# A change to a kernel

A Trainium2 kernel in raw Bass. Each change is traced through the code before it is run; then its result is given, and at the end why.

## The inputs

The reference program's inputs, by name, type and shape:

~~~text
x: float32 [4, 512, 512]
ctx_1024: float32 [4, 512, 256]
L0_xattn_in_proj_w: float32 [512, 256]
L0_xattn_conv_w: float32 [512, 4]
L0_xattn_conv_b: float32 [512]
L0_xattn_x_proj_w: float32 [48, 512]
L0_xattn_dt_proj_w: float32 [512, 16]
L0_xattn_dt_proj_b: float32 [512]
L0_xattn_A_log: float32 [512, 16]
L0_xattn_D: float32 [512]
L0_ffn_wa: float32 [512, 16]
L0_ffn_rg: float32 [16, 512, 256]
L0_ffn_rgb: float32 [16, 256]
L0_ffn_rw1: float32 [16, 512, 256]
L0_ffn_rb1: float32 [16, 256]
L0_ffn_rw2: float32 [16, 256, 512]
L0_ffn_rb2: float32 [16, 512]
L0_ffn_sg: float32 [2, 512, 256]
L0_ffn_sgb: float32 [2, 256]
L0_ffn_sw1: float32 [2, 512, 256]
L0_ffn_sb1: float32 [2, 256]
L0_ffn_sw2: float32 [2, 256, 512]
L0_ffn_sb2: float32 [2, 512]
~~~

## The kernel

This version passes the check below. Parts that the changes do not touch are left out, as marked.

~~~python
from contextlib import ExitStack
import concourse.bass as bass
from concourse import mybir
F32 = mybir.dt.float32
F32R = mybir.dt.float32r
I32 = mybir.dt.int32
U32 = mybir.dt.uint32
ALU = mybir.AluOpType
ACT = mybir.ActivationFunctionType
AX_X = mybir.AxisListType.X
P = 128
BANK = 512
B, L, D = 4, 512, 512
DM, DI, DS, DR, DC = 256, 512, 16, 16, 4
E, SH, F, TOPK = 16, 2, 256, 2
T = B * L
NT = T // P
LT = L // P
EC = DI // P
KC = D // P
MC = DM // P
FC = F // P
STEPS = B * DS
# ... lines 24 to 28 left out
XD = DR + 2 * DS
EPS = 1e-5
def kernel_body(nc, x, ctx_t, in_proj_t, conv_w, conv_b, x_proj_t, dt_proj_t, dt_b,
# ... lines 32 to 35 left out
    with ExitStack() as ctx:
        def sb(name, shape, dt=F32):
            return ctx.enter_context(nc.sbuf_tensor(name, shape, dt))
        def sem(name):
            return ctx.enter_context(nc.semaphore(name))
        ps = ctx.enter_context(nc.psum_tensor("ps", [P, 8, BANK], F32))
        r0 = sb("r0", [P, 10240])
        with ExitStack() as first:
            mem = first.enter_context(nc.sbuf_tensor("mem", [P, 3 * EC * T], F32))
            acc = first.enter_context(nc.sbuf_tensor("acc", [P, NT, DI], F32))
        split = sb("split", [P, 3 * EC * T])
        acc_again = sb("acc_again", [P, NT * DI])
        ru, rd, rt = (mem[:, i * EC * T:(i + 1) * EC * T] for i in range(3))
        split_u, split_d, split_t = (split[:, i * EC * T:(i + 1) * EC * T] for i in range(3))
        def view(region, start, *shape):
            n = 1
            for s in shape:
                n *= s
            v = region[:, start:start + n]
            if len(shape) == 2:
                v = v.rearrange("p (a b) -> p a b", b=shape[1])
            if len(shape) == 3:
                v = v.rearrange("p (a b c) -> p a b c", b=shape[1], c=shape[2])
            return v
# ... lines 60 to 69 stand in the diff
        one_e = view(r0, 4096, 2, EC, L)
        PROJ_BANK = DT_BANK = (0, 1, 4, 5)
        TURN_BANK = (6, 7, 2, 3)
        decay = view(r0, 0, 2, EC, L)
        state = view(r0, 4096, 2, EC, L)
        dbu_t = view(ru, 0, 2, LT, DI)
        cb = view(ru, 4096, CROWS, L)
# ... lines 77 to 83 left out
        Y_BANK = 4
        xb = (view(r0, 8192, LT, D), view(r0, 0, LT, D))
# ... lines 86 to 112 stand in the diff
        ident = sb("ident", [P, P])
        before = sb("before", [P, P])
        ones = sb("ones", [P, P])
        xproj_sb = sb("xproj_sb", [P, EC, XD])
# ... lines 117 to 119 left out
        dtb_sb = sb("dtb_sb", [P, EC])
        dskip_sb = sb("dskip_sb", [P, EC])
        nega = sb("nega", [P, EC, DS])
        bc = sb("bc", [P, NT, XD])
        wa_raw = sb("wa_raw", [P, KC, E])
        wa_rest = sb("wa_rest", [P, KC, E])
        wa_head = sb("wa_head", [P, KC, E])
        sbg_sb = sb("sbg_sb", [P, SH, FC])
        sb1_sb = sb("sb1_sb", [P, SH, FC])
        sb2_sb = sb("sb2_sb", [P, SH, D])
# ... lines 130 to 132 left out
        shift = sb("shift", [P, 4])
# ... lines 134 to 182 left out
        blk_load = sb("blk_load", [P, NBLK], I32)
        blk_slot = sb("blk_slot", [P, NBLK], I32)
# ... lines 185 to 196 stand in the diff
        ln2_stat ln2_aggr ln2_var ln2_rstd xn_ready xnt_ready xnt_copied base_xn base_ready logits_ready
        xn_even_stored xn_odd_stored b2s_made
        aff_ready top_made topf_made hot_made member_made rank_ready count_ready
        cnt_made nblk_made base_made place_made picked_made slotf_made slots_ready
# ... lines 201 to 207 stand in the diff
        S = {n: sem(n) for n in names}
        def tile(tensor, t):
            return tensor[:, bass.ds(t, 1)].rearrange("p o n -> p (o n)")
        def since(eng, semaphore, count):
            if not (isinstance(count, int) and count <= 0):
                eng.wait_ge(semaphore, count)
        def wait_apart(eng, semaphore, count):
            eng.wait_ge(semaphore, count)
            eng.sem_inc(S["waits_passed"], 1)
# ... lines 217 to 223 left out
        def _(sp):
# ... lines 225 to 235 left out
            sp.dma_start(wa_raw[:], wa).then_inc(s["loaded_shared"], 16)
            sp.dma_start(sbg_sb[:], s_bg).then_inc(s["loaded_shared"], 16)
            sp.dma_start(sb1_sb[:], s_b1).then_inc(s["loaded_shared"], 16)
            sp.dma_start(sb2_sb[:], s_b2.unsqueeze(0).to_broadcast([P, SH, D])).then_inc(s["loaded_shared"], 16)
            sp.wait_ge(s["u_ready"], NT)
            sp.dma_start(xb[0], x[0]).then_inc(s["x_even"], 16)
            for b in range(B):
                sp.wait_ge(s["xd_copied"], b + 1)
                sp.dma_start(cm_dram[b], x_dbl[DR + DS:XD, b]).then_inc(s["cm_stored"], 16)
            sp.wait_ge(s["cm_stored"], 16 * B)
            sp.wait_ge(s["dut_ready"], NT)
            for k in range(STEPS):
                if k >= CROWS:
                    sp.wait_ge(s["weighed_p"], pool_units(k - CROWS + 1))
# ... lines 250 to 262 stand in the diff
                    sp.wait_ge(s["gate_ready"], (b + 1) * EC)
                    sp.dma_start(xb[b % 2], x[b + 2]).then_inc(s["x_odd" if b % 2 else "x_even"], 16)
# ... lines 265 to 284 left out
                    wait_apart(sp, s["o_ready"], j - SLOTS + 1)
                load(down_w, r_down, "down", j, r)
# ... lines 287 to 302 stand in the diff
                for r in range(RING):
                    load_down(RING * jj + r, r)
# ... lines 305 to 310 left out
        def _(pool):
            s = S
            pool.memset(ident[:], 0.0).then_inc(s["consts_zeroed"], 1)
# ... lines 314 to 327 left out
            pool.dma_start(xn_dram[T:T + P, :], no_rows).then_inc(s["pad_stored"], 16)
            pool.dma_start(out[T:T + P, :], no_rows).then_inc(s["pad_stored"], 16)
# ... lines 330 to 332 left out
            pool.tensor_scalar(early_f[:], tok_f[:], float(T), 1.0, ALU.subtract, ALU.mult).then_inc(s["consts_made"], 1)
            pool.tensor_scalar(pad_f[:], tok_f[:, 0:1], float(T), 1.0, ALU.add, ALU.mult).then_inc(s["consts_made"], 1)
# ... lines 335 to 354 stand in the diff
                pool.tensor_tensor(rstd[:], var_eps[:], minus_half[:], ALU.pow).then_inc(s["ln1_rstd"], 1)
            less_lost(0)
# ... lines 357 to 362 left out
            pool.wait_ge(s["dut_copied_a"], NT // 4)
            pool.wait_ge(s["dut_copied_v"], NT // 4)
            pool.wait_ge(s["bc_copied"], B)
            def turned_product(k):
                t = (k // DS) * LT + LT - 1
                since(pool, s["dbu_ready"], EC * (k - 1))
                pool.tensor_scalar(dbu_t[:, k % 2, LT - 1], du_t[:, t], bc[:, t, DR + k % DS:DR + k % DS + 1],
                                   1.0, ALU.mult, ALU.mult).then_inc(s["dbut_made_p"], 1)
            def weigh(k):
                pool.wait_ge(s[f"cb_{k % CROWS}"], 16 * (k // CROWS + 1))
                for ec in on_pool(k):
# ... lines 374 to 379 stand in the diff
                if k == DS - 2:
                    pool.wait_ge(s["dut_copied_a"], NT // 2)
                    pool.wait_ge(s["dut_copied_v"], NT // 2)
# ... lines 383 to 390 stand in the diff
                pool.tensor_tensor(rstd2[:], var_eps2[:], minus_half[:], ALU.pow).then_inc(s["ln2_rstd"], 1)
            def base(b):
                for lt in range(LT):
                    t = b * LT + lt
                    pool.wait_ge(s["xn_ready"], t + 1)
# ... lines 396 to 415 stand in the diff
            rstd_second(2)
            base(2)
            rstd_second(3)
            base(3)
            def store_base(t):
                pool.wait_ge(s["so_added"], t + 1)
                pool.dma_start(out[t * P:(t + 1) * P, :], acc[:, t]).then_inc(s["early_stored" if t < NT // 2 else "late_stored"], 16)
# ... lines 423 to 459 left out
        def _(act):
# ... lines 461 to 467 left out
            def last_tap(i):
                act.wait_ge(s["proj_ready"], i + 1)
                since(act, s["u_ready"], i - 3)
                act.activation(conv[:, i % 4], ps[:, PROJ_BANK[i % 4]], ACT.Identity, bias=convb_sb[:, i % EC:i % EC + 1],
                               scale=convw_sb[:, i % EC, DC - 1:DC]).then_inc(s["conv_first"], 1)
            def silu(i):
                b, ec = i // EC, i % EC
                act.wait_ge(s["conv_done"], i + 1)
                act.activation(u[:, b, ec], conv[:, i % 4], ACT.Silu).then_inc(s["u_ready"], 1)
            def copy_x_dbl(b):
                act.wait_ge(s["xd_ready"], b + 1)
                act.copy(x_dbl[0:XD, b], ps[0:XD, 2]).then_inc(s["xd_copied"], 1)
            def copy_bc(b):
# ... lines 481 to 499 stand in the diff
                    last_tap(i + 1)
                silu(i)
# ... lines 502 to 504 left out
            def exponential(b):
                since(act, s["relu_less"], b - 1)
                for ec in range(EC):
                    act.wait_ge(s["dt_ready"], b * EC + ec + 1)
                    act.activation(e_abs[:, b % 2, ec], ps[:, DT_BANK[ec]], ACT.Abs,
                                   bias=dtb_sb[:, ec:ec + 1]).then_inc(s["abs_made"], 1)
                act.wait_ge(s["abs_made"], EC * (b + 1))
                act.activation(e_abs[:, b % 2], e_abs[:, b % 2], ACT.Exp, scale=-1.0).then_inc(s["exp_made"], 1)
# ... lines 513 to 533 left out
            act.wait_ge(s["cm_stored"], 16 * B)
            copy_du(3)
            act.wait_ge(s["nega_made"], 2)
            act.wait_ge(s["delta_ready"], B)
            def decays(k):
# ... lines 539 to 545 stand in the diff
                for lt in A_TILES:
# ... lines 547 to 552 stand in the diff
            for k in range(1, STEPS):
# ... lines 554 to 564 stand in the diff
                    t = b * LT + lt
                    act.wait_ge(s["xnt_ready"], t + 1)
                    if b >= 2:
                        act.wait_ge(s["sh_ready"], SH * FC * (b - 1))
                        act.wait_ge(s["scores_ready"], b - 1)
                    act.copy(one_pass(x_head[b % 2][:, :, lt * P:(lt + 1) * P]), ps[:, SIDE_BANK[lt]].rearrange(
                        "p (k n) -> p k n", n=P)).then_inc(s["xnt_copied"], 1)
            def gelu(i):
                q = i % (SH * FC)
                act.wait_ge(s["sh_ready"], i + 1)
                since(act, s["sy_ready"], i - 1)
                act.activation(sg[:, i % 2], ps[:, 2 * (i % 2)], ACT.Gelu,
                               bias=sbg_sb[:, q // FC, q % FC:q % FC + 1]).then_inc(s["sg_ready"], 1)
            def hidden_heads(i):
                q = i % (SH * FC)
                act.wait_ge(s["sy_ready"], i + 1)
                act.copy(one_pass(sy_head[:, q]), sy_raw[:, q]).then_inc(s["syh_made"], 1)
            def copy_scores(b):
                act.wait_ge(s["scores_ready"], b + 1)
                since(act, s["logits_ready"], LT * (b - 1))
                act.copy(scores[b % 2], ps[0:E, SIDE_BANK[1]]).then_inc(s["scores_copied"], 1)
            def copy_logits(first, last):
                act.wait_ge(s["logits_ready"], LT * (last + 1))
# ... lines 588 to 605 stand in the diff
            copy_scores(0)
            gelu(3)
# ... lines 608 to 676 left out
        def _(dve):
            s = S
            for i in range(NT):
                dve.wait_ge(s["conv_first"], i + 1)
                c, ec = conv[:, i % 4], i % EC
                for back in range(1, DC):
                    if back > 1:
                        dve.wait_ge(s["conv_tap"], (DC - 2) * i + back - 1)
                    dve.scalar_tensor_tensor(
                        out=c[:, back:L], in0=ps[:, PROJ_BANK[i % 4], 0:L - back],
                        scalar=convw_sb[:, ec, DC - 1 - back:DC - back], in1=c[:, back:L],
                        op0=ALU.mult, op1=ALU.add).then_inc(s["conv_done" if back == DC - 1 else "conv_tap"], 1)
# ... lines 689 to 698 stand in the diff
                                         op1=ALU.subtract).then_inc(s["lost_made"], 1)
# ... lines 700 to 709 stand in the diff
            def delta_u(b):
# ... lines 711 to 717 stand in the diff
                    dve.bn_stats(stats[:, ec], xb[b % 2][:, ec]).then_inc(s["ln1_stat"], 1)
                dve.wait_ge(s["ln1_stat"], EC * (b + 1))
# ... lines 720 to 722 left out
                since(dve, s["gate_ready"], EC * b)
                dve.tensor_scalar(var_eps[:], meanvar[:, :, 1], EPS, None, ALU.add).then_inc(s["ln1_var"], 1)
                dve.wait_ge(s["ln1_rstd"], b + 1)
                dve.scalar_tensor_tensor(out=shift[:], in0=meanvar[:, :, 0], scalar=-1.0, in1=rstd[:],
                                         op0=ALU.mult, op1=ALU.mult).then_inc(s["ln1_ready"], 1)
# ... lines 728 to 731 left out
                    dve.tensor_copy(du_t[:, t], ps[:, TURN_BANK[lt]]).then_inc(s["dut_copied_v"], 1)
# ... lines 733 to 750 left out
            copy_du(1)
            copy_du(2)
# ... lines 753 to 759 stand in the diff
                    since(dve, s["y_turned"], EC * (k - 2) + ec + 2)
                    dve.wait_ge(s["decay_ready"], EC * k + ec + 2)
                    dve.wait_ge(s["dbu_ready"], EC * k + ec + 2)
                    dve.tensor_tensor_scan(state[:, half, ec:ec + 2].rearrange("p e l -> p (e l)"),
                                           decay[:, half, ec:ec + 2].rearrange("p e l -> p (e l)"),
                                           ps[:, ec:ec + 2].rearrange("p e l -> p (e l)"), 0.0, ALU.mult,
                                           ALU.add).then_inc(s["state_ready"], 2)
            def weigh(k):
                dve.wait_ge(s[f"cb_{k % CROWS}"], 16 * (k // CROWS + 1))
# ... lines 769 to 779 stand in the diff
            for k in range(STEPS):
# ... lines 781 to 795 stand in the diff
                    dve.bn_stats(stats2[:, lt], acc[:, t]).then_inc(s["ln2_stat"], 1)
                    dve.wait_ge(s["ln2_stat"], t + 1)
                    dve.bn_aggr(meanvar2[:, lt], stats2[:, lt]).then_inc(s["ln2_aggr"], 1)
            def normed(b):
                dve.wait_ge(s["ln2_aggr"], LT * (b + 1))
                dve.tensor_scalar(var_eps2[:], meanvar2[:, :, 1], EPS, None, ALU.add).then_inc(s["ln2_var"], 1)
                dve.wait_ge(s["ln2_rstd"], b + 1)
                if b >= 2:
                    dve.wait_ge(s["xn_odd_stored" if b % 2 else "xn_even_stored"], 16 * LT * (b // 2))
                    dve.wait_ge(s["xnt_ready"], LT * (b - 1))
                    dve.wait_ge(s["base_xn"], LT * (b - 1))
                for lt in range(LT):
                    dve.tensor_scalar(xn[b % 2][:, lt], acc[:, b * LT + lt], meanvar2[:, lt, 0:1], rstd2[:, lt:lt + 1],
                                      ALU.subtract, ALU.mult).then_inc(s["xn_ready"], 1)
            def token_rests(b):
                for lt in range(LT):
                    t = b * LT + lt
                    dve.wait_ge(s["xnt_copied"], t + 1)
                    cols = slice(lt * P, (lt + 1) * P)
                    dve.tensor_tensor(one_pass(x_rest[b % 2][:, :, cols]), ps[:, SIDE_BANK[lt]].rearrange("p (k n) -> p k n", n=P),
                                      x_head[b % 2][:, :, cols], ALU.subtract).then_inc(s["xr_made"], 1)
# ... lines 817 to 819 left out
                dve.tensor_tensor(one_pass(sy_rest[:, q]), sy_raw[:, q], sy_head[:, q], ALU.subtract).then_inc(s["syr_made"], 1)
# ... lines 821 to 832 left out
                    dve.tensor_tensor(acc[:, t], ps[:, 6 + lt % 2], acc[:, t], ALU.add).then_inc(s["so_added"], 1)
# ... lines 834 to 941 left out
            every, early, late = range(LT), range(LT // 2), range(LT // 2, LT)
# ... lines 943 to 1040 left out
        def _(pe):
            s = S
            def project_in(b):
                pe.wait_ge(s[f"ctx_{b}"], 16)
                for ec in range(EC):
                    i = b * EC + ec
                    since(pe, s["conv_done"], i - 3)
                    for mc in range(MC):
                        mm = pe.matmul(ps[:, PROJ_BANK[i % 4]], inp_sb[:, mc, ec * P:(ec + 1) * P],
                                       ctx_sb[:, mc, b * L:(b + 1) * L], start=(mc == 0), stop=(mc == MC - 1))
                    mm.then_inc(s["proj_ready"], 1)
            def project_x(b):
                pe.wait_ge(s["u_ready"], EC * (b + 1))
                since(pe, s["xd_copied"], b)
                for ec in range(EC):
# ... lines 1056 to 1074 stand in the diff
                    since(pe, s["relu_made"], EC * (b - 1) + ec + 1)
                    pe.matmul(ps[:, DT_BANK[ec]], dtproj_sb[:, ec * P:(ec + 1) * P], x_dbl[0:DR, b],
                              start=True, stop=True).then_inc(s["dt_ready"], 1)
            def turn_du(b):
                if b < 2:
                    pe.wait_ge(s["du_made"], b + 1)
# ... lines 1081 to 1087 stand in the diff
                    since(pe, s["dut_copied_v" if lt % 2 else "dut_copied_a"], 2 * (b - 1) + lt // 2 + 1)
                    for ec in range(EC):
                        mm = pe.transpose(ps[:, TURN_BANK[lt], ec * P:(ec + 1) * P], u[:, b, ec, lt * P:(lt + 1) * P], ident[:])
                    mm.then_inc(s["dut_ready"], 1)
            pe.wait_ge(s["loaded_first"], 16 * 3)
            project_in(0)
            pe.wait_ge(s["loaded_scan"], 16 * 5)
            pe.wait_ge(s["consts_made"], 2)
            for b in range(1, B):
# ... lines 1097 to 1108 left out
            pe.wait_ge(s["dut_copied_a"], NT // 2)
            pe.wait_ge(s["dut_copied_v"], NT // 2)
            def products(k, ecs):
                pe.wait_ge(s["dbut_made_p"], k + 1)
                pe.wait_ge(s["dbut_made_a"], len(A_TILES) * (k + 1))
                for ec in ecs:
                    since(pe, s["state_ready"], EC * (k - 1) + ec + 1)
# ... lines 1116 to 1145 stand in the diff
                since(pe, s["logits_copied"], b - 1)
# ... lines 1147 to 1156 stand in the diff
                    pe.wait_ge(s["scores_copied"], b)
                for lt in range(LT):
                    pe.wait_ge(s["xn_ready"], b * LT + lt + 1)
                    for kc in range(KC):
                        mm = pe.transpose(ps[:, SIDE_BANK[lt], kc * P:(kc + 1) * P], xn[b % 2][:, lt, kc * P:(kc + 1) * P], ident[:])
                    mm.then_inc(s["xnt_ready"], 1)
            def split_product(to, operands, first=True, last=True):
                n = len(operands)
                for i, (l_head, l_rest, r_head, r_rest) in enumerate(operands):
                    pe.matmul(to, one_pass(l_head), one_pass(r_head), start=(first and i == 0), stop=False)
                    pe.matmul(to, one_pass(l_head), one_pass(r_rest), start=False, stop=False)
                    mm = pe.matmul(to, one_pass(l_rest), one_pass(r_head), start=False,
                                   stop=(last and i == n - 1))
                return mm
            def logits(b):
                pe.wait_ge(s["xr_made"], LT * (b + 1))
                if b + 1 < B:
                    pe.wait_ge(s["gated"], LT * (b + 2))
                split_product(ps[0:E, SIDE_BANK[1]],
                              [(wa_head[:, kc], wa_rest[:, kc], x_head[b % 2][:, kc], x_rest[b % 2][:, kc])
                               for kc in range(KC)]).then_inc(s["scores_ready"], 1)
            def turn_logits(b):
                pe.wait_ge(s["scores_copied"], b + 1)
                if b == 2:
                    pe.wait_ge(s["xr_made"], LT * B)
                for lt in range(LT):
                    t = b * LT + lt
                    pe.transpose(ps[:, SIDE_BANK[0], t * E:(t + 1) * E], scores[b % 2][:, lt * P:(lt + 1) * P],
                                 ident[0:E, 0:E]).then_inc(s["logits_ready"], 1)
# ... lines 1186 to 1192 stand in the diff
                    col = part * F + fc * P
                    mm = split_product(ps[:, 2 * (i % 2) + part],
                                       [(sup_head[:, e, kc, col:col + P], sup_rest[:, e, kc, col:col + P],
                                         x_head[b % 2][:, kc], x_rest[b % 2][:, kc]) for kc in range(KC)])
# ... lines 1197 to 1203 stand in the diff
                for lt in tiles:
                    t = b * LT + lt
                    since(pe, s["so_added"], t - 1)
                    cols = slice(lt * P, (lt + 1) * P)
                    for q in range(SH * FC):
                        pe.wait_ge(s["syr_made"], SH * FC * b + q + 1)
                        mm = split_product(ps[:, 6 + lt % 2],
                                           [(sy_head[:, q, cols], sy_rest[:, q, cols], sdown_head[:, q // FC, q % FC],
                                             sdown_rest[:, q // FC, q % FC])], first=(q == 0), last=(q == SH * FC - 1))
                    mm.then_inc(s["so_ready"], 1)
            def count_and_rank():
                pe.wait_ge(s["member_made"], 1)
                for t in range(NT):
                    mm = pe.matmul(ps[:, SIDE_BANK[0], 0:E], one_pass(ones[:]), one_pass(member[:, t]), start=(t == 0), stop=(t == NT - 1))
                mm.then_inc(s["count_ready"], 1)
                pe.matmul(ps[:, SIDE_BANK[1], 0:NT * E], one_pass(before[:]), one_pass(member[:].rearrange("p t e -> p (t e)")), start=True, stop=False)
                for t in range(NT - 1):
                    mm = pe.matmul(ps[:, SIDE_BANK[1], (t + 1) * E:NT * E], one_pass(ones[:]),
                                   one_pass(member[:, t:t + 1]).to_broadcast([P, NT - 1 - t, E]), start=False, stop=(t == NT - 2))
                mm.then_inc(s["rank_ready"], 1)
            def list_pairs(g):
# ... lines 1225 to 1227 left out
                    pe.wait_ge(s["cnt_made"], 1)
                for i in range(GROUP):
# ... lines 1230 to 1238 stand in the diff
            up_shared(1)
            up_shared(2)
            pe.wait_ge(s["war_made"], 1)
# ... lines 1242 to 1246 left out
            turn_gates(2)
# ... lines 1248 to 1282 left out
            def turn_tokens(j, r, round_):
                pe.wait_ge(s[f"xg_{r}"], 16 * (round_ + 1))
                since(pe, s["xgt_copied"], j - 1)
                for kc in range(KC):
                    mm = pe.transpose(ps[:, 4 + r % 2, kc * P:(kc + 1) * P], xg[:, r, kc * P:(kc + 1) * P], ident[:])
                mm.then_inc(s["xgt_ready"], 1)
            def up(j, r, round_):
# ... lines 1290 to 1293 left out
                for kc in range(KC):
                    mm = pe.matmul(ps[:, r % 2], xgt[:, r % 2, kc * P:(kc + 1) * P], up_weights(slot_j, kc),
                                   start=(kc == 0), stop=(kc == KC - 1))
                mm.then_inc(s["h_ready"], 1)
            def turn_hidden(j, r):
                pe.wait_ge(s["hy_ready"], j + 1)
                since(pe, s["hyt_copied"], j - 1)
                for fc in range(FC):
                    mm = pe.transpose(ps[:, 2 + r % 2, fc * P:(fc + 1) * P], hy[:, r % 2, fc * P:(fc + 1) * P], ident[:])
                mm.then_inc(s["hyt_ready"], 1)
            def down(j, r, round_):
# ... lines 1305 to 1308 left out
                for fc in range(FC):
                    mm = pe.matmul(ps[:, 6 + r % 2], hyt[:, r % 2, fc * P:(fc + 1) * P], down_weights(slot_j, fc),
# ... lines 1311 to 1380 left out
~~~

## The check

Each version is built for the chip and then run in the instruction-level simulator with its race detector on. The run must end, and the outputs must be finite and agree with the reference within bounds. A version can fail by a data race, a semaphore race, a deadlock, NaN or inf, wrong values, a read of memory that it has not written, or a refusal by the build. The simulator fills memory that was never written with NaN and refuses most reads of bytes that still belong to an earlier tile.

## Change 1, to the kernel above

~~~diff
--- before.py
+++ after.py
@@ -60,10 +60,10 @@
         ctx_sb = view(rt, 0, MC, T)
         inp_sb = view(rt, MC * T, MC, DI)
         u = view(ru, 0, B, EC * L).rearrange("p b (e l) -> p b e l", l=L)
-        delta = view(rd, 0, EC, T)
+        delta = view(rd, 0, B, EC * L).rearrange("p b (e l) -> p b e l", l=L)
         du_t = view(rt, 0, NT, DI)
         x_dbl = view(rt, 3 * T, B, L)
-        d_u = view(r0, 4096, 2, EC, L)
+        d_u = acc[:].rearrange("p t d -> p (t d)").rearrange("p (b e l) -> p b e l", e=EC, l=L)
         no_rows = view(rd, 7680, D)
         conv = view(r0, 8192, 4, L)
         e_abs = view(r0, 0, 2, EC, L)
@@ -86,27 +86,32 @@
         xn = (view(r0, 6144, LT, D), view(r0, 2048, LT, D))
         gate = view(r0, 4096, EC, L)
         SIDE_BANK = (4, 5, 6, 7)
-        x_head, x_rest = (tuple(view(split_d, (2 * i + part) * KC * L, KC, L) for i in range(2)) for part in range(2))
-        sup_raw = view(rt, 0, SH, KC * 2 * F).rearrange("p s (k f) -> p s k f", k=KC)
-        sup_head, sup_rest = (view(split_u, part * SH * KC * 2 * F, SH, KC * 2 * F).rearrange("p s (k f) -> p s k f", k=KC)
-                              for part in range(2))
-        sdown_raw = view(rt, SH * FC * D, SH, FC * D).rearrange("p s (c d) -> p s c d", c=FC)
-        sdown_head, sdown_rest = (view(split_t, part * SH * FC * D, SH, FC * D).rearrange("p s (c d) -> p s c d", c=FC)
-                                  for part in range(2))
-        sy_raw = view(rt, 2 * SH * FC * D + SH * FC * L, SH * FC, L)
-        sy_head, sy_rest = (view(split_t, 2 * SH * FC * D + part * SH * FC * L, SH * FC, L) for part in range(2))
+        x_head, x_rest = (tuple(view(split_u, (2 * i + part) * KC * L, KC, L) for i in range(2)) for part in range(2))
+        UPS, DOWNS = SH * KC * 2 * F, SH * FC * D
+        HALF = UPS // SH // 2
+        sup_raw, sdown_raw = view(rt, 0, UPS), view(rt, UPS, DOWNS)
+        sup_head_all, sup_rest_all = view(split_d, 0, UPS), view(split_t, 0, UPS)
+        sdown_head_all, sdown_rest_all = view(split_d, UPS, DOWNS), view(split_t, UPS, DOWNS)
+        sup_head, sup_rest = (v.rearrange("p (s k f) -> p s k f", s=SH, k=KC) for v in (sup_head_all, sup_rest_all))
+        sdown_head, sdown_rest = (v.rearrange("p (s c d) -> p s c d", s=SH, c=FC) for v in (sdown_head_all, sdown_rest_all))
+        sy_raw = view(rt, UPS + DOWNS, SH * FC, L)
+        sy_head, sy_rest = (view(region, UPS + DOWNS, SH * FC, L) for region in (split_d, split_t))
+        gates_of = (view(rd, UPS + DOWNS, EC, L), gate, gate, gate)
+        GATE_BANK = ((0, 1, 2, 3), SIDE_BANK, SIDE_BANK, SIDE_BANK)
+        SPLIT_AT = {2 * DS + 8: 0, 2 * DS + 11: 1, 2 * DS + 14: 2, 3 * DS + 1: 3, 3 * DS + 8: 4, 3 * DS + 11: 5}
         def one_pass(ap):
             return ap.bitcast(F32R)
         UP = KC * 2 * F
         up_w = view(r0, 0, SLOTS, UP)
         xg = view(r0, 10240 - RING * D, RING, D)
-        B2_AT = EC * T - E // 2 * D
-        LATE_AT = B2_AT + E * D + E * 2 * F
+        B1_AT = EC * T - E // 2 * D
+        B2_AT = B1_AT + E * 2 * F
+        LATE_AT = B2_AT + E * D
         down_w = view(mem, 0, SLOTS, FC * D).rearrange("p s (c d) -> p s c d", c=FC)
         b2_all = view(mem, B2_AT, E, D)
         xgt = view(mem, LATE_AT, 2, D)
         hyt = view(mem, LATE_AT + 4 * D, 2, F)
-        b1_all = view(acc_again, 0, E, 2 * F)
+        b1_all = view(mem, B1_AT, E, 2 * F)
         hb = view(mem, LATE_AT + 2 * D, 2, 2 * F)
         hg = view(mem, LATE_AT + 4 * D + 4 * F, 2, F)
         hy = view(mem, LATE_AT + 4 * D + 6 * F, 2, F)
@@ -185,12 +190,12 @@
         ids = sb("ids", [P, NBLK], U32)
         row_w = sb("row_w", [P, NBLK])
         names = """
-        waits_passed loaded_first loaded_scan loaded_b1 loaded_b2 loaded_shared loaded_sdown
+        waits_passed loaded_first loaded_scan loaded_b1 loaded_b2 loaded_shared loaded_sup loaded_sdown
         ctx_0 ctx_1 ctx_2 ctx_3
         consts_zeroed consts_made dskip_made nega_made
         proj_ready conv_first conv_tap conv_done u_ready
         xd_ready xd_copied bc_ready bc_copied dt_ready relu_made abs_made exp_made onep_made lost_made
-        ln_made relu_less delta_ready du_made du_last dut_ready dut_copied_a dut_copied_v dsk_ready dsk_copied
+        ln_made relu_less delta_ready du_made du_last dut_ready dut_copied_a dut_copied_v
         decay_zeroed decay_ready dbut_made_p dbut_made_a dbu_ready state_ready weighed_p weighed_v y_turned y_drained
         cm_stored cb_0 cb_1 cb_2 cb_3 cb_4 cb_5 cb_6 cb_7
         x_even x_odd ln1_stat ln1_aggr ln1_var ln1_rstd ln1_ready gate_ready gt_ready gated x1_ready
@@ -201,7 +206,7 @@
         wsum_made weights_ready
         blkc_made new_made bar_made run_made blocks_ready slotrow_made rowhot_made blkhot_made blkval_made group_listed ids_listed ids_ready
         early_stored late_stored pad_stored
-        sh_ready sg_ready sy_ready syh_made syr_made suph_made supr_made sdh_made sdr_made wah_made war_made xr_made scores_ready scores_copied logits_copied so_ready so_added
+        sh_ready sg_ready sy_ready syh_made syr_made wh_made wr_made wah_made war_made xr_made scores_ready scores_copied logits_copied so_ready so_added
         up_0 up_1 up_2 up_3 down_0 down_1 down_2 down_3 xg_0 xg_1 xg_2 xg_3 xgt_ready xgt_copied h_ready
         hb_ready hg_ready hy_ready hyt_ready hyt_copied o_ready yb_ready y_ready y_even y_odd
         """.split()
@@ -250,13 +255,14 @@
                     sp.wait_ge(s["weighed_v"], vector_units(k - CROWS + 1))
                 sp.dma_start(cb[:, k % CROWS], cm_dram[k // DS, k % DS].unsqueeze(0).to_broadcast([P, L])).then_inc(
                     s[f"cb_{k % CROWS}"], 16)
-                if k == 3 * DS:
+                if k == 2 * DS + 4:
                     sp.wait_ge(s["dbu_ready"], EC * 2 * DS)
-                    sp.dma_start(sup_raw, s_up).then_inc(s["loaded_shared"], 16)
+                    sp.dma_start(sup_raw.rearrange("p (s n) -> p s n", s=SH), s_up.rearrange("p s k f -> p s (k f)")).then_inc(s["loaded_sup"], 16)
+                if k == 3 * DS + 4:
+                    sp.wait_ge(s["dbu_ready"], EC * 3 * DS)
+                    sp.dma_start(sdown_raw.rearrange("p (s n) -> p s n", s=SH), s_down.rearrange("p s c d -> p s (c d)")).then_inc(s["loaded_sdown"], 16)
             sp.wait_ge(s["state_ready"], EC * STEPS)
             sp.dma_start(xb[1], x[1]).then_inc(s["x_odd"], 16)
-            sp.wait_ge(s["supr_made"], SH)
-            sp.dma_start(sdown_raw, s_down).then_inc(s["loaded_sdown"], 16)
             for b in range(B):
                 if b + 2 < B:
                     sp.wait_ge(s["x1_ready"], (b + 1) * LT)
@@ -287,16 +293,15 @@
             for j in range(SLOTS):
                 load_up(j, j)
             sp.wait_ge(s["sh_ready"], SH * FC * (B - 1))
-            sp.dma_start(b2_all[:, E // 2:E], r_b2[E // 2:E].unsqueeze(0).to_broadcast([P, E // 2, D])).then_inc(s["loaded_b2"], 16)
-            sp.wait_ge(s["early_stored"], 16 * NT // 2)
-            sp.dma_start(b1_all[:, 0:E // 2], r_b1[0:E // 2].unsqueeze(0).to_broadcast([P, E // 2, 2 * F])).then_inc(s["loaded_b1"], 16)
-            sp.wait_ge(s["sh_ready"], SH * FC * B)
             for j in range(SLOTS):
                 load_down(j, j)
+            sp.wait_ge(s["sh_ready"], SH * FC * B)
+            for part in range(2):
+                es = slice(part * E // 2, (part + 1) * E // 2)
+                sp.dma_start(b1_all[:, es], r_b1[es].unsqueeze(0).to_broadcast([P, E // 2, 2 * F])).then_inc(s["loaded_b1"], 16)
+            sp.dma_start(b2_all[:, E // 2:E], r_b2[E // 2:E].unsqueeze(0).to_broadcast([P, E // 2, D])).then_inc(s["loaded_b2"], 16)
             sp.wait_ge(s["so_ready"], NT)
             sp.dma_start(b2_all[:, 0:E // 2], r_b2[0:E // 2].unsqueeze(0).to_broadcast([P, E // 2, D])).then_inc(s["loaded_b2"], 16)
-            sp.wait_ge(s["late_stored"], 16 * NT // 2)
-            sp.dma_start(b1_all[:, E // 2:E], r_b1[E // 2:E].unsqueeze(0).to_broadcast([P, E // 2, 2 * F])).then_inc(s["loaded_b1"], 16)
             for j in range(2, RING):
                 load_up(j + 2, (j + 2) % RING)
             with sp.Fori(1, (NBLK - 2) // RING) as jj:
@@ -335,20 +340,19 @@
             pool.wait_ge(s["loaded_scan"], 16 * 5)
             for b in range(B):
                 pool.wait_ge(s["u_ready"], EC * (b + 1))
-                since(pool, s["dsk_ready"], LT * (b - 1))
                 for ec in range(EC):
-                    pool.tensor_scalar(d_u[:, b % 2, ec], u[:, b, ec], dskip_sb[:, ec:ec + 1], 1.0,
+                    pool.tensor_scalar(d_u[:, b, ec], u[:, b, ec], dskip_sb[:, ec:ec + 1], 1.0,
                                        ALU.mult, ALU.mult).then_inc(s["dskip_made"], 1)
             def less_lost(b):
                 pool.wait_ge(s["lost_made"], b + 1)
                 pool.wait_ge(s["relu_made"], EC * (b + 1))
-                d = delta[:, :, b * L:(b + 1) * L]
+                d = delta[:, b]
                 pool.tensor_tensor(d, d, e_abs[:, b % 2], ALU.subtract).then_inc(s["relu_less"], 1)
             def delta_u(b):
                 pool.wait_ge(s["delta_ready"], b + 1)
                 pool.wait_ge(s["xd_ready"], b + 1)
                 pool.wait_ge(s["dskip_made"], EC * (b + 1))
-                pool.tensor_tensor(u[:, b], delta[:, :, b * L:(b + 1) * L], u[:, b], ALU.mult).then_inc(s["du_made"], 1)
+                pool.tensor_tensor(u[:, b], delta[:, b], u[:, b], ALU.mult).then_inc(s["du_made"], 1)
             def rstd_first(b):
                 pool.wait_ge(s["ln1_var"], b + 1)
                 since(pool, s["gate_ready"], EC * b)
@@ -374,6 +378,16 @@
                     pool.wait_ge(s["state_ready"], EC * k + 2 * (ec // 2) + 2)
                     pool.tensor_tensor(state[:, k % 2, ec], state[:, k % 2, ec], cb[:, k % CROWS], ALU.mult).then_inc(
                         s["weighed_p"], 1)
+            def rest(to, value, head, made):
+                pool.tensor_tensor(one_pass(to), value, head, ALU.subtract).then_inc(s[made], 1)
+            def weight_rests(c):
+                pool.wait_ge(s["wh_made"], c + 1)
+                if c < 4:
+                    cols = slice(c * HALF, (c + 1) * HALF)
+                    rest(sup_rest_all[:, cols], sup_raw[:, cols], sup_head_all[:, cols], "wr_made")
+                else:
+                    cols = slice((c - 4) * HALF, (c - 3) * HALF)
+                    rest(sdown_rest_all[:, cols], sdown_raw[:, cols], sdown_head_all[:, cols], "wr_made")
             turned_product(0)
             turned_product(1)
             for k in range(STEPS):
@@ -383,8 +397,13 @@
                 if k + 2 < STEPS:
                     turned_product(k + 2)
                 weigh(k)
-            pool.wait_ge(s["loaded_shared"], 16 * 5)
-            pool.tensor_tensor(sb2_sb[:, 0], sb2_sb[:, 0], sb2_sb[:, 1], ALU.add).then_inc(s["b2s_made"], 1)
+                if k == 2 * DS:
+                    pool.wait_ge(s["loaded_shared"], 16 * 4)
+                    pool.tensor_tensor(sb2_sb[:, 0], sb2_sb[:, 0], sb2_sb[:, 1], ALU.add).then_inc(s["b2s_made"], 1)
+                    pool.wait_ge(s["wah_made"], 1)
+                    rest(wa_rest[:], wa_raw[:], wa_head[:], "war_made")
+                if k in SPLIT_AT:
+                    weight_rests(SPLIT_AT[k])
             pool.wait_ge(s["b2s_made"], 1)
             def rstd_second(b):
                 pool.wait_ge(s["ln2_var"], b + 1)
@@ -396,20 +415,10 @@
                     pool.tensor_tensor(acc[:, t], acc[:, t], xn[b % 2][:, lt], ALU.add).then_inc(s["base_xn"], 1)
                     pool.wait_ge(s["base_xn"], t + 1)
                     pool.tensor_tensor(acc[:, t], acc[:, t], sb2_sb[:, 0], ALU.add).then_inc(s["base_ready"], 1)
-            def rest(to, value, head, made):
-                pool.tensor_tensor(one_pass(to), value, head, ALU.subtract).then_inc(s[made], 1)
-            pool.wait_ge(s["wah_made"], 1)
-            rest(wa_rest[:], wa_raw[:], wa_head[:], "war_made")
-            for e in range(SH):
-                pool.wait_ge(s["suph_made"], e + 1)
-                rest(sup_rest[:, e], sup_raw[:, e], sup_head[:, e], "supr_made")
-                if e == 0:
-                    rstd_second(0)
+            rstd_second(0)
             rstd_first(1)
             base(0)
             rstd_second(1)
-            pool.wait_ge(s["sdh_made"], 1)
-            rest(sdown_rest, sdown_raw, sdown_head, "sdr_made")
             rstd_first(2)
             base(1)
             rstd_first(3)
@@ -481,19 +490,11 @@
                 act.wait_ge(s["bc_ready"], b + 1)
                 act.copy(bc[:, b * LT:(b + 1) * LT].rearrange("p t c -> p (t c)"),
                          ps[:, 3, 0:LT * XD]).then_inc(s["bc_copied"], 1)
-            def copy_d_u(t):
-                act.wait_ge(s["dsk_ready"], t + 1)
-                act.copy(acc[:, t], ps[:, 6 + t % 2]).then_inc(s["dsk_copied"], 1)
             def copies(b, part):
                 if part == 1:
                     copy_x_dbl(b)
-                    copy_d_u(LT * b)
                 if part == 2:
-                    copy_d_u(LT * b + 1)
                     copy_bc(b)
-                if part == 3:
-                    copy_d_u(LT * b + 2)
-                    copy_d_u(LT * b + 3)
             last_tap(0)
             for i in range(NT):
                 if i + 1 < NT:
@@ -539,7 +540,7 @@
                 b, n = k // DS, k % DS
                 for ec in range(EC):
                     since(act, s["state_ready"], EC * (k - 2) + ec + 1)
-                    act.activation(decay[:, k % 2, ec, 1:L], delta[:, ec, b * L + 1:(b + 1) * L], ACT.Exp,
+                    act.activation(decay[:, k % 2, ec, 1:L], delta[:, b, ec, 1:L], ACT.Exp,
                                    scale=nega[:, ec, n:n + 1]).then_inc(s["decay_ready"], 1)
             def turned_products(k):
                 since(act, s["dbu_ready"], EC * (k - 1))
@@ -547,6 +548,19 @@
                     t = (k // DS) * LT + lt
                     act.activation(dbu_t[:, k % 2, lt], du_t[:, t], ACT.Copy,
                                    scale=bc[:, t, DR + k % DS:DR + k % DS + 1]).then_inc(s["dbut_made_a"], 1)
+            def drain(b):
+                act.wait_ge(s["y_turned"], EC * DS * (b + 1))
+                for lt in range(LT):
+                    act.copy(acc[:, b * LT + lt], ps[:, Y_BANK + lt]).then_inc(s["y_drained"], 1)
+            def weight_heads(c):
+                if c < 4:
+                    act.wait_ge(s["loaded_sup"], 16)
+                    cols = slice(c * HALF, (c + 1) * HALF)
+                    act.copy(one_pass(sup_head_all[:, cols]), sup_raw[:, cols]).then_inc(s["wh_made"], 1)
+                else:
+                    act.wait_ge(s["loaded_sdown"], 16)
+                    cols = slice((c - 4) * HALF, (c - 3) * HALF)
+                    act.copy(one_pass(sdown_head_all[:, cols]), sdown_raw[:, cols]).then_inc(s["wh_made"], 1)
             turned_products(0)
             decays(0)
             turned_products(1)
@@ -554,11 +568,20 @@
                 decays(k)
                 if k + 1 < STEPS:
                     turned_products(k + 1)
+                if k % DS == 2 and k > DS:
+                    drain(k // DS - 1)
+                if k == 2 * DS:
+                    act.wait_ge(s["loaded_shared"], 16 * 4)
+                    act.copy(one_pass(wa_head[:]), wa_raw[:]).then_inc(s["wah_made"], 1)
+                if k in SPLIT_AT:
+                    weight_heads(SPLIT_AT[k])
             def gates(b):
                 act.wait_ge(s["ln1_ready"], b + 1)
+                if b == 0:
+                    act.wait_ge(s["decay_ready"], EC * STEPS)
                 since(act, s["gt_ready"], LT * b)
                 for ec in range(EC):
-                    act.activation(gate[:, ec], xb[b % 2][:, ec], ACT.Silu, bias=shift[:, ec:ec + 1],
+                    act.activation(gates_of[b][:, ec], xb[b % 2][:, ec], ACT.Silu, bias=shift[:, ec:ec + 1],
                                    scale=rstd[:, ec:ec + 1]).then_inc(s["gate_ready"], 1)
             def turn_normed(b):
                 for lt in range(LT):
@@ -588,18 +611,12 @@
                 act.copy(aff[:, first * LT:(last + 1) * LT].rearrange("p t e -> p (t e)"),
                          ps[:, SIDE_BANK[0], first * LT * E:(last + 1) * LT * E]).then_inc(s["logits_copied"], 1)
             act.preload_act_table(ACT.Silu)
-            act.wait_ge(s["loaded_shared"], 16 * 5)
-            act.copy(one_pass(wa_head[:]), wa_raw[:]).then_inc(s["wah_made"], 1)
-            act.wait_ge(s["y_turned"], EC * STEPS)
             gates(0)
-            act.copy(one_pass(sup_head[:, 0]), sup_raw[:, 0]).then_inc(s["suph_made"], 1)
-            act.copy(one_pass(sup_head[:, 1]), sup_raw[:, 1]).then_inc(s["suph_made"], 1)
+            drain(B - 1)
             turn_normed(0)
             gates(1)
             gelu(0)
             gelu(1)
-            act.wait_ge(s["loaded_sdown"], 16)
-            act.copy(one_pass(sdown_head), sdown_raw).then_inc(s["sdh_made"], 1)
             hidden_heads(0)
             gelu(2)
             hidden_heads(1)
@@ -689,10 +706,7 @@
             def one_and_lost(b):
                 e_b, one_b = e_abs[:, b % 2], one_e[:, b % 2]
                 dve.wait_ge(s["exp_made"], b + 1)
-                if b < 2:
-                    dve.wait_ge(s["dsk_ready"], LT * (B - 2 + b + 1))
-                else:
-                    dve.wait_ge(s["delta_ready"], b - 1)
+                since(dve, s["delta_ready"], b - 1)
                 dve.tensor_scalar(one_b, e_b, 1.0, None, ALU.add).then_inc(s["onep_made"], 1)
                 dve.wait_ge(s["onep_made"], b + 1)
                 dve.scalar_tensor_tensor(out=e_b, in0=one_b, scalar=-1.0, in1=e_b, op0=ALU.add,
@@ -700,10 +714,10 @@
             def relu(b):
                 for ec in range(EC):
                     dve.wait_ge(s["abs_made"], b * EC + ec + 1)
-                    dve.tensor_scalar(delta[:, ec, b * L:(b + 1) * L], ps[:, DT_BANK[ec]], dtb_sb[:, ec:ec + 1], 0.0,
+                    dve.tensor_scalar(delta[:, b, ec], ps[:, DT_BANK[ec]], dtb_sb[:, ec:ec + 1], 0.0,
                                       ALU.add, ALU.max).then_inc(s["relu_made"], 1)
             def add_logarithm(b):
-                d = delta[:, :, b * L:(b + 1) * L]
+                d = delta[:, b]
                 dve.wait_ge(s["ln_made"], b + 1)
                 dve.wait_ge(s["relu_less"], b + 1)
                 dve.tensor_tensor(d, one_e[:, b % 2], d, ALU.add).then_inc(s["delta_ready"], 1)
@@ -711,7 +725,7 @@
                 dve.wait_ge(s["delta_ready"], b + 1)
                 dve.wait_ge(s["xd_ready"], b + 1)
                 dve.wait_ge(s["dskip_made"], EC * (b + 1))
-                dve.tensor_tensor(u[:, b], delta[:, :, b * L:(b + 1) * L], u[:, b], ALU.mult).then_inc(s["du_last"], 1)
+                dve.tensor_tensor(u[:, b], delta[:, b], u[:, b], ALU.mult).then_inc(s["du_last"], 1)
             def first_norm(b):
                 dve.wait_ge(s["x_odd" if b % 2 else "x_even"], 16 * (b // 2 + 1))
                 for ec in range(EC):
@@ -753,7 +767,6 @@
             dve.wait_ge(s["cm_stored"], 16 * B)
             copy_du(3)
             dve.wait_ge(s["bc_copied"], B)
-            dve.wait_ge(s["dsk_copied"], NT)
             def scans(k):
                 half = k % 2
                 for ec in range(0, EC, 2):
@@ -769,11 +782,6 @@
                 dve.wait_ge(s["state_ready"], EC * (k + 1))
                 dve.tensor_tensor(state[:, k % 2, EC - 1], state[:, k % 2, EC - 1], cb[:, k % CROWS], ALU.mult).then_inc(
                     s["weighed_v"], 1)
-            def drain(b):
-                dve.wait_ge(s["y_turned"], EC * DS * (b + 1))
-                for lt in range(LT):
-                    t = b * LT + lt
-                    dve.tensor_tensor(acc[:, t], ps[:, Y_BANK + lt], acc[:, t], ALU.add).then_inc(s["y_drained"], 1)
             for half in range(2):
                 dve.memset(decay[:, half, :, 0:1], 0.0).then_inc(s["decay_zeroed"], 1)
             dve.wait_ge(s["decay_zeroed"], 2)
@@ -781,15 +789,12 @@
                 scans(k)
                 if k % 2 == 1:
                     weigh(k - 1)
-                if k % DS == 1 and k > DS:
-                    drain(k // DS - 1)
-            drain(B - 1)
             def gate_and_add(b, tiles):
                 for lt in tiles:
                     t = b * LT + lt
-                    dve.wait_ge(s["y_drained"], NT)
+                    dve.wait_ge(s["y_drained"], t + 1)
                     dve.wait_ge(s["gt_ready"], t + 1)
-                    dve.tensor_tensor(acc[:, t], ps[:, SIDE_BANK[lt]], acc[:, t], ALU.mult).then_inc(s["gated"], 1)
+                    dve.tensor_tensor(acc[:, t], ps[:, GATE_BANK[b][lt]], acc[:, t], ALU.mult).then_inc(s["gated"], 1)
                     dve.wait_ge(s["gated"], t + 1)
                     dve.tensor_tensor(acc[:, t], acc[:, t], xb[b % 2][:, lt], ALU.add).then_inc(s["x1_ready"], 1)
                     dve.wait_ge(s["x1_ready"], t + 1)
@@ -1056,19 +1061,11 @@
                     mm = pe.matmul(ps[0:XD, 2], xproj_sb[:, ec, :], u[:, b, ec],
                                    start=(ec == 0), stop=(ec == EC - 1))
                 mm.then_inc(s["xd_ready"], 1)
-                for lt in range(LT):
-                    t = b * LT + lt
-                    pe.wait_ge(s["dskip_made"], EC * (b + 1))
-                    since(pe, s["dsk_copied"], t - 1)
-                    for ec in range(EC):
-                        mm = pe.transpose(ps[:, 6 + t % 2, ec * P:(ec + 1) * P], d_u[:, b % 2, ec, lt * P:(lt + 1) * P], ident[:])
-                    mm.then_inc(s["dsk_ready"], 1)
-                    if lt == 1:
-                        pe.wait_ge(s["xd_copied"], b + 1)
-                        since(pe, s["bc_copied"], b)
-                        for i in range(LT):
-                            mm = pe.transpose(ps[:, 3, i * XD:(i + 1) * XD], x_dbl[0:XD, b, i * P:(i + 1) * P], ident[0:XD, 0:XD])
-                        mm.then_inc(s["bc_ready"], 1)
+                pe.wait_ge(s["xd_copied"], b + 1)
+                since(pe, s["bc_copied"], b)
+                for i in range(LT):
+                    mm = pe.transpose(ps[:, 3, i * XD:(i + 1) * XD], x_dbl[0:XD, b, i * P:(i + 1) * P], ident[0:XD, 0:XD])
+                mm.then_inc(s["bc_ready"], 1)
             def project_dt(b):
                 pe.wait_ge(s["xd_copied"], b + 1)
                 for ec in range(EC):
@@ -1081,7 +1078,6 @@
                 else:
                     pe.wait_ge(s["du_last"], b - 1)
                 if b == 0:
-                    pe.wait_ge(s["dsk_copied"], NT)
                     pe.wait_ge(s["bc_copied"], B)
                 for lt in range(LT):
                     t = b * LT + lt
@@ -1116,30 +1112,25 @@
                     for lt in range(LT):
                         mm = pe.transpose(ps[:, ec, lt * P:(lt + 1) * P], dbu_t[:, k % 2, lt, ec * P:(ec + 1) * P], ident[:])
                     mm.then_inc(s["dbu_ready"], 1)
+            def seed(b):
+                pe.wait_ge(s["dskip_made"], EC * (b + 1))
+                for lt in range(LT):
+                    since(pe, s["y_drained"], LT * (b - 1) + lt + 1)
+                    for ec in range(EC):
+                        pe.matmul(ps[:, Y_BANK + lt, ec * P:(ec + 1) * P], d_u[:, b, ec, lt * P:(lt + 1) * P], ident[:],
+                                  is_transpose=True, start=(ec == 0), stop=False)
             def sum_states(k, ecs):
-                b, n = k // DS, k % DS
+                n = k % DS
                 for ec in ecs:
                     if ec in on_pool(k):
                         pe.wait_ge(s["weighed_p"], pool_units(k) + ec + 1)
                     else:
                         pe.wait_ge(s["weighed_v"], vector_units(k) + 1)
                     for lt in range(LT):
-                        if n == 0 and ec == 0:
-                            since(pe, s["y_drained"], LT * (b - 1) + lt + 1)
                         mm = pe.matmul(ps[:, Y_BANK + lt, ec * P:(ec + 1) * P], state[:, k % 2, ec, lt * P:(lt + 1) * P],
-                                       ident[:], is_transpose=True, start=(n == 0 and ec == 0),
+                                       ident[:], is_transpose=True, start=False,
                                        stop=(n == DS - 1 and ec == EC - 1))
                     mm.then_inc(s["y_turned"], 1)
-            early, late = range(EC // 2), range(EC // 2, EC)
-            products(0, range(EC))
-            products(1, range(EC))
-            for k in range(STEPS):
-                if k + 2 < STEPS:
-                    products(k + 2, early)
-                sum_states(k, early)
-                if k + 2 < STEPS:
-                    products(k + 2, late)
-                sum_states(k, late)
             def turn_gates(b):
                 pe.wait_ge(s["gate_ready"], EC * (b + 1))
                 since(pe, s["xr_made"], LT * b)
@@ -1147,10 +1138,28 @@
                 if b == 2:
                     pe.wait_ge(s["so_added"], LT)
                 for lt in range(LT):
+                    if b == 0:
+                        pe.wait_ge(s["state_ready"], EC * (STEPS - 1) + lt // 2 * 2 + 2)
                     for ec in range(EC):
-                        mm = pe.transpose(ps[:, SIDE_BANK[lt], ec * P:(ec + 1) * P], gate[:, ec, lt * P:(lt + 1) * P], ident[:])
+                        mm = pe.transpose(ps[:, GATE_BANK[b][lt], ec * P:(ec + 1) * P], gates_of[b][:, ec, lt * P:(lt + 1) * P], ident[:])
                     mm.then_inc(s["gt_ready"], 1)
+            early, late = range(EC // 2), range(EC // 2, EC)
+            products(0, range(EC))
+            products(1, range(EC))
+            for k in range(STEPS):
+                if k + 2 < STEPS:
+                    products(k + 2, early)
+                if k % DS == 0:
+                    seed(k // DS)
+                if k == STEPS - 1:
+                    turn_gates(0)
+                sum_states(k, early)
+                if k + 2 < STEPS:
+                    products(k + 2, late)
+                sum_states(k, late)
             def turn_normed(b):
+                if b == 0:
+                    pe.wait_ge(s["y_drained"], NT)
                 if b in (1, 2):
                     pe.wait_ge(s["logits_copied"], b)
                 if b == 3:
@@ -1186,7 +1195,8 @@
             def up_shared(i):
                 b, q = i // (SH * FC), i % (SH * FC)
                 e, fc = q // FC, q % FC
-                since(pe, s["supr_made"], e + 1 if b == 0 else 0)
+                if i == 0:
+                    pe.wait_ge(s["wr_made"], len(SPLIT_AT))
                 pe.wait_ge(s["xr_made"], LT * (b + 1))
                 since(pe, s["sy_ready"], i - 1)
                 for part in range(2):
@@ -1197,7 +1207,6 @@
                 mm.then_inc(s["sh_ready"], 1)
             def down_shared(b, tiles=range(LT)):
                 if b == 0:
-                    pe.wait_ge(s["sdr_made"], 1)
                     pe.wait_ge(s["xr_made"], LT * 2)
                 if b == 1:
                     pe.wait_ge(s["xr_made"], LT * B)
@@ -1230,9 +1239,7 @@
                     mm = pe.matmul(ps[:, SIDE_BANK[0], 0:2 * NBLK], row_hot[:, g % 2, i], blk_val[:, g % 2, i],
                                    start=(g == 0 and i == 0), stop=(g == 2 * TOPK - 1 and i == GROUP - 1))
                 mm.then_inc(s["ids_listed" if g == 2 * TOPK - 1 else "group_listed"], 1)
-            pe.wait_ge(s["loaded_shared"], 16 * 5)
-            pe.wait_ge(s["y_drained"], NT)
-            turn_gates(0)
+            pe.wait_ge(s["loaded_shared"], 16 * 4)
             turn_normed(0)
             up_shared(0)
             turn_gates(1)
~~~

### Trace

1. The diff, hunk by hunk.
 - Views: `delta` becomes batch-major in `rd`. `d_u` moves from `r0` to `acc`. `x_head`/`x_rest` move to `split_u`, weight heads to `split_d`, rests to `split_t`. New names include `gates_of`, `GATE_BANK` and `SPLIT_AT`; `b1_all` moves into `mem`.
 - Semaphores: adds `loaded_sup`, `wh_made`, `wr_made`; drops `dsk_*`, `suph_made`, `supr_made`, `sdh_made`, `sdr_made`.
 - SP: raw weight loads move into the scan loop; the `b1`, `b2` and down loads are reordered.
 - Pool: `d_u` per batch without the `dsk_ready` wait; weight rests inside the scan.
 - ACT: `copy_d_u` removed; takes over `drain`, the heads and an earlier `gates(0)`.
 - DVE: `drain` removed; `gate_and_add` waits `y_drained` at `t + 1` instead of `NT`.
 - PE: D-skip transposes removed; `seed(b)` starts banks 4–7; `turn_gates(0)` runs at k = 63 into banks 0–3.

2. Sizes. `UPS` = 2·4·512 = 4096, `DOWNS` = 2048, `HALF` = 1024. In `split_d`, heads fill 0–4096 and 4096–6144, and `sy_head` 6144–8192. `split_t` has the same layout, and each rest lies exactly over its raw value. For the `sup` and `sdown` weights `rest(...)` is thus an in-place subtract at equal addresses, legal on Pool in SBUF. In `mem`, `B1_AT` = 4096, `B2_AT` = 12288 and `LATE_AT` = 20480, unchanged; `hy` ends at 24576. The space fits.

3. Does `d_u` in `acc` get lost? It holds 4·4·512 = 8192 floats, and batch b is tiles 4b to 4b+3. `drain(b)` overwrites those tiles after `y_turned` reaches 64(b+1), which PE raises after `seed(b)`. The Trainium skill's TensorE page says matmuls start and complete in program order, so the seed has read `d_u` by then. The seed itself waits `dskip_made`.

4. Accumulation. `seed` has `start=(ec == 0)` per bank: the first transpose clears the bank's bits, the next three overwrite their own columns, and `sum_states` with `start=False` adds. That agrees with the skill's PSUM rule for fp32. For banks 4–7 at k = 0, PE has waited for every `dut_copied` and, through `du_last`, for the delta work that read the DT banks.

5. Can PE and ACT lock up on the drain? At k = 32, `seed(2)` waits `y_drained` up to 8, raised by ACT at its k = 34. ACT needs `state_ready` for scan 32 and `dbu_ready` 136, meaning products through 33. PE issued those by its k = 31 trip, and scan 32 needs only `y_turned` up to 124. No cycle. The first trip, `seed(1)` at 16 with `drain(0)` at 18, has the same offsets; the last is `drain(2)` at ACT's k = 50. The final `drain(3)` follows `gates(0)`, which waits for nothing from `sum_states(63)`.

6. SP at k = 36 waits `dbu_ready` 128: products through 31, which need weighing only to about 29, while `cb` rows through 36 are issued. At k = 52 it waits 192, products through 47. Both proceed. `sup_raw` covers `du_t` tiles 0–7 and `sdown_raw` tiles 8–11; those counts show the scaled copies of those batches have been consumed.

7. Are heads written over live `delta`? Heads 0–3 cover batches 0 and 1 from k = 40; `decays(40)` has already waited for scans through 38, and each scan waited `decay_ready`. Heads 4–5 cover batch 2 from k = 56, with scans through 54 seen. `gates(0)` covers batch 3, closed by `act.wait_ge(s["decay_ready"], EC * STEPS)`.

8. Pool at k = 32 waits `wah_made`, which ACT raises at its own k = 32 after `loaded_shared` reaches 64. The four printed loads give 64. ACT's trip needs only scans through 30, so Pool is not needed past that point.

9. Banks 0–3 at k = 63: `turn_gates(0)` waits `state_ready` 254 for lt 0, 1 and 256 for lt 2, 3, so scan 63 has finished reading each pair. Later, `up_shared(0)` writes banks 0 and 1 after `xr_made` reaches 4, which follows the gate multiplies through the norm chain. These close.

10. Removed waits: the old `gate_and_add` waited `y_drained` `NT`. What did that cover besides `acc`? It implied `y_turned` 256, that is, PE had finished `sum_states(63)`. The new wait for batch 0 is `t + 1`, at most 4, which `drain(0)` satisfied at k = 18. The other wait is `gt_ready`, and PE now issues `turn_gates(0)` before `sum_states(k, early)` for k = 63.

11. Who writes next in that chain? `normed(0)` writes `xn[0]` = `view(r0, 6144, LT, D)`, floats 6144–8192. `state` is `view(r0, 4096, 2, EC, L)`; its half 1 starts at 4096 + 2048 = 6144 and ends at 8192. Since 63 % 2 = 1, `sum_states(63)` reads exactly those bytes as `state[:, k % 2, ec, ...]`: tile lt of `xn[0]` is `state[1, ec=lt]`.

12. Does another wait order them? `normed(0)` waits `ln2_aggr` and `ln2_rstd`; the extra waits sit under `if b >= 2`. `ln2_aggr` comes from DVE's own chain behind `gt_ready` ≤ 4. `ln2_rstd` comes from Pool's `rstd_second(0)`, behind Pool's loop: that follows Pool's `weigh(63)`, the writer PE waits for, not PE's read. `first_norm(1)` cannot supply the order, since its `ln1_rstd` 2 comes from `rstd_first(1)`, queued after `rstd_second(0)`, which itself waits for the variance in `normed(0)`. PE's `y_drained` `NT` wait in `turn_normed(0)` guards the banks and comes after `xn_ready`, too late. So nothing printed orders PE's last state reads before DVE's write. DVE's call sites lie in omitted lines 834–1040; no wait there is visible.

13. Is the neighbouring region safe? `gate` at 4096 is state half 0, written by `gates(1)` after ACT's `drain(3)`, which waits `y_turned` 256. `xb[1]` lies over decay half 0 and follows `state_ready` 256. Only `xn[0]` lost its cover.

14. Tail loads: `load_down` over `x_head[0]` follows `sh_ready` 12, and `b1_all` over `x_head[1]` and `sup_head` follows 16. Whether `logits(3)` precedes the last `up_shared` lies in omitted lines and is left open.

15. Weighing: no deadlock, uninitialised read or illegal operand shows. The one fault is the shortened wait, which leaves DVE's `xn[0]` write unordered against PE's read of state half 1 at k = 63. The DVE chain is long, so values may well survive, but a race detector that goes by ordering should report it. The forecast is a data race, with the omitted call sites the main doubt.

Verdict before the run: it fails with a data race (chance of passing: 24 in 100).

### Result

The version failed with a data race.

~~~text
RaceCondition: Single-core race (core 0)
WRITE(r0) without proper synchronization with prior op READ(r0) which is PE instruction #2257, but this WRITE is only synchronized with PE instructions through #2256.
Prior Instruction I-9359 :  PE Matmult wait:S[weighed_p]>=221 out=[dt.float32@ps_set+2048:[[4096, 128], [1, 128]]] in=[dt.float32@ident_set:[[128, 128], [1, 128]], dt.float32@r0_set+6144:[[10240, 128], [1, 128]]] start_tensor_calc=False stop_tensor_calc=False is_transpose=True tile_size=(128, 128) tile_position=(0, 0) 
Current Instruction I-5243 : DVE TensorScalarPtr wait:S[ln2_rstd]>=1 out=[dt.float32@r0_set+6144:[[10240, 128], [1, 512]]] in=[dt.float32@acc_set:[[8192, 128], [1, 512]], dt.float32@meanvar2_set:[[8, 128], [1, 1]], dt.float32@rstd2_set:[[4, 128], [1, 1]]] op0=AluOpType.subtract reverse0=False op1=AluOpType.mult reverse1=False apply_transpose=False is_tensor_scalar_addr=False is_scalar_tensor_tensor=False is_tensor_tensor_scan=False negate_second_output=False  update:S[xn_ready]++1
~~~

## Trying a fix

Steps 10 to 12 found it: PE instruction #2257 reads `state` half 1 at `r0_set+6144`, waiting `weighed_p` 221, while DVE's `normed(0)` writes `xn[0]` there after only `ln2_rstd` 1. DVE must wait for `y_turned` `EC * STEPS`, placed at the write so the earlier gating stays.

~~~diff
--- before.py
+++ after.py
@@ -806,4 +806,5 @@
                 dve.tensor_scalar(var_eps2[:], meanvar2[:, :, 1], EPS, None, ALU.add).then_inc(s["ln2_var"], 1)
                 dve.wait_ge(s["ln2_rstd"], b + 1)
+                dve.wait_ge(s["y_turned"], EC * STEPS)
                 if b >= 2:
                     dve.wait_ge(s["xn_odd_stored" if b % 2 else "xn_even_stored"], 16 * LT * (b // 2))
~~~

Count 256 is raised by PE's last `sum_states(63)` transpose, so every read of `state` precedes the write to `xn[0]`. No cycle appears: those transposes need Pool's weighing and `turn_gates(0)`, which need nothing from `normed(0)`. The wait adds no space. The remaining risk is a second fault the first one hid, chiefly the tail loads over `x_head`, whose order against `logits(3)` rests on left-out lines. Chance of passing: 83 in 100.

The patched version passed the check.

The pass confirms that the wait orders DVE's `xn[0]` write after PE's last `state` reads; it was not run on a chip. It cures the fault, and gives up any overlap of the first `xn[0]` tiles with transposes of later `ec`. For b ≥ 1 the wait is already met. "after only `ln2_rstd` 1" is too narrow: `normed(0)` also waits `ln2_aggr` for 4, which does not cover those reads either.

## Why change 1 failed

The deciding rule is from the Trainium skill's page "Trainium Architecture — The Big Picture": engines run in parallel, and unsynchronised access to the same memory is a real hazard.

Before the change, `turn_gates(0)` stood after PE's loop, so `gt_ready` itself followed the last reads, and four more lines gave the order: ACT's `y_turned` wait before `gates(0)`, PE's `y_drained` wait before `turn_gates(0)`, `gate_and_add`'s wait for `NT`, and DVE's own `drain(B - 1)`. The change removes, moves or weakens all five.

A chip is exposed too; no run here shows how often timing would spoil the sums.

The trace in hindsight. The forecast was right, by the right cause: steps 10 to 12 decide it and hold in that.

Step 12 is false in "comes after `xn_ready`, too late". `turn_normed(0)` waits `y_drained` for `NT` before its `xn_ready` waits; the wait is useless here because it holds PE, not DVE's write.

Step 8 is false in "needs only scans through 30". ACT's trip 32 also needs `dbu_ready` 128, by `turned_products(33)`; that is met by products through 31, so the conclusion stands.

Step 1 is false in two details that do not bear on the verdict: ACT already made the weight heads before the change, and SP already loaded `sup_raw` inside the scan loop, at k = 48, so only the `sdown_raw` load moves into it.

The DVE call sites in step 12 and the tail in step 14 rest on left-out lines. The message confirms that no wait there ordered the write. The patched version's pass settles the tail doubt for the check.

To carry over. When a step is moved ahead of a loop's last reads, or a wait for a final count is shortened to a per-tile one, list every buffer the old order also protected, including later views over the same bytes. A chain that waits for the producer of data does not wait for another engine's read of it.
